# Attention row-block loop: order of exponentials, P-transpose splits, residuals and the last score block across ScalarE, VectorE and TensorE

A Trainium2 kernel in raw Bass, reviewed for correctness before it was run.

## The reference

~~~python
import numpy as np
import jax
import jax.numpy as jnp
def _softmax(x, axis=-1):
    return jax.nn.softmax(x, axis=axis)
def _gelu(x):
    return jax.nn.gelu(x, approximate=True)
def _silu(x):
    return jax.nn.silu(x)
def _sigmoid(x):
    return jax.nn.sigmoid(x)
def _layernorm(x, axis=-1, eps=1e-05):
    m = jnp.mean(x, axis=axis, keepdims=True)
    v = jnp.var(x, axis=axis, keepdims=True)
    return (x - m) / jnp.sqrt(v + eps)
def _scatter_add(tgt, idx, src, axis=0):
    return tgt.at[idx].add(src)
def _segment_sum(src, seg, n):
    return jax.ops.segment_sum(src, seg, n)
kernel_name = 'mk_seq_preln_d1_jaxref_r4_d938a2'
def setup_inputs(seed: int=0):
    np.random.seed(seed)
    _w = jnp.asarray
    def _L0_attn_setup():
        import jax, jax.numpy as jnp
        import numpy as np
        H = 1024
        D = H // 4
        key = jax.random.key(seed)
        k1, k2, k3, k4, k5 = jax.random.split(key, 5)
        x = jax.random.normal(k1, (4, 1024, H), dtype=jnp.float32)
        s_in = 1.0 / np.sqrt(H)
        Wqkv = jax.random.normal(k2, (H, 3 * D), dtype=jnp.float32) * s_in
        bqkv = jax.random.normal(k3, (3 * D,), dtype=jnp.float32) * 0.01
        Wo = jax.random.normal(k4, (D, H), dtype=jnp.float32) * (1.0 / np.sqrt(D))
        bo = jax.random.normal(k5, (H,), dtype=jnp.float32) * 0.01
        return {'x': x, 'Wqkv': Wqkv, 'bqkv': bqkv, 'Wo': Wo, 'bo': bo}
    _L0_attn_in = _L0_attn_setup()
    def _L0_ffn_setup():
        import jax, jax.numpy as jnp
        import numpy as np
        HID, INT, LAT, NE, K = (1024, 2048, 512, 8, 2)
        LN_EPS = 1e-05
        def _layernorm(x, gamma, beta):
            mu = jnp.mean(x, axis=-1, keepdims=True)
            var = jnp.var(x, axis=-1, keepdims=True)
            return (x - mu) * jax.lax.rsqrt(var + LN_EPS) * gamma + beta
        key = jax.random.key(seed)
        ks = jax.random.split(key, 8)
        s = lambda d: 1.0 / np.sqrt(d)
        return {'hidden_states': jax.random.normal(ks[0], (4, 512, HID), jnp.float32), 'gate_w': jax.random.normal(ks[1], (HID, NE), jnp.float32) * s(HID), 'up_w': jax.random.normal(ks[2], (HID, INT), jnp.float32) * s(HID), 'down_w': jax.random.normal(ks[3], (INT, HID), jnp.float32) * s(INT), 'fc1_w': jax.random.normal(ks[4], (HID, LAT), jnp.float32) * s(HID), 'fc2_w': jax.random.normal(ks[5], (LAT, HID), jnp.float32) * s(LAT), 'expert_w': jax.random.normal(ks[6], (LAT, LAT), jnp.float32), 'ln_gamma': jnp.ones((HID,), jnp.float32), 'ln_beta': jnp.zeros((HID,), jnp.float32)}
    _L0_ffn_in = _L0_ffn_setup()
    _d = {'L0_attn_x': _L0_attn_in['x'], 'L0_attn_Wqkv': _L0_attn_in['Wqkv'], 'L0_attn_bqkv': _L0_attn_in['bqkv'], 'L0_attn_Wo': _L0_attn_in['Wo'], 'L0_attn_bo': _L0_attn_in['bo'], 'L0_ffn_gate_w': _L0_ffn_in['gate_w'], 'L0_ffn_up_w': _L0_ffn_in['up_w'], 'L0_ffn_down_w': _L0_ffn_in['down_w'], 'L0_ffn_fc1_w': _L0_ffn_in['fc1_w'], 'L0_ffn_fc2_w': _L0_ffn_in['fc2_w'], 'L0_ffn_expert_w': _L0_ffn_in['expert_w'], 'L0_ffn_ln_gamma': _L0_ffn_in['ln_gamma'], 'L0_ffn_ln_beta': _L0_ffn_in['ln_beta']}
    _x0 = _d['L0_attn_x']
    _d['L0_attn_x'] = jax.random.normal(jax.random.fold_in(jax.random.key(seed), 1), (2, 2048, 1024), dtype=_x0.dtype)
    del _x0
    return _d
def reference(L0_attn_x, L0_attn_Wqkv, L0_attn_bqkv, L0_attn_Wo, L0_attn_bo, L0_ffn_gate_w, L0_ffn_up_w, L0_ffn_down_w, L0_ffn_fc1_w, L0_ffn_fc2_w, L0_ffn_expert_w, L0_ffn_ln_gamma, L0_ffn_ln_beta):
    def _L0_attn_ref(x, Wqkv, bqkv, Wo, bo):
        import jax, jax.numpy as jnp
        import numpy as np
        H = 1024
        D = H // 4
        B, S, C = x.shape
        d = C // 4
        qkv = jnp.einsum('bsc,cf->bsf', x, Wqkv) + bqkv
        qkv = qkv.reshape(B, S, 3, d)
        q, k, v = (qkv[:, :, 0], qkv[:, :, 1], qkv[:, :, 2])
        scale = 1.0 / jnp.sqrt(jnp.float32(d)).astype(x.dtype)
        attn = jnp.einsum('bqd,bkd->bqk', q, k) * scale
        attn = jax.nn.softmax(attn, axis=-1)
        out = jnp.einsum('bqk,bkd->bqd', attn, v)
        return jnp.einsum('bqd,dc->bqc', out, Wo) + bo
    def _L0_ffn_ref(hidden_states, gate_w, up_w, down_w, fc1_w, fc2_w, expert_w, ln_gamma, ln_beta):
        import jax, jax.numpy as jnp
        import numpy as np
        HID, INT, LAT, NE, K = (1024, 2048, 512, 8, 2)
        LN_EPS = 1e-05
        def _layernorm(x, gamma, beta):
            mu = jnp.mean(x, axis=-1, keepdims=True)
            var = jnp.var(x, axis=-1, keepdims=True)
            return (x - mu) * jax.lax.rsqrt(var + LN_EPS) * gamma + beta
        logits = jnp.einsum('bsh,he->bse', hidden_states, gate_w)
        routing_weights, selected_experts = jax.lax.top_k(logits, K)
        h = jax.nn.relu(jnp.einsum('bsh,hi->bsi', hidden_states, up_w)) ** 2
        shared_out = jnp.einsum('bsi,ih->bsh', h, down_w)
        x_latent = jnp.einsum('bsh,hl->bsl', hidden_states, fc1_w)
        expert_out = jnp.einsum('bsl,lm->bsm', x_latent, expert_w)
        moe_out = expert_out * jnp.sum(routing_weights, axis=-1, keepdims=True)
        routed_out = jnp.einsum('bsl,lh->bsh', moe_out, fc2_w)
        return _layernorm(shared_out + routed_out, ln_gamma, ln_beta)
    x = L0_attn_x
    x = x + _L0_attn_ref(_layernorm(x, axis=-1), L0_attn_Wqkv, L0_attn_bqkv, L0_attn_Wo, L0_attn_bo)
    x = x + _L0_ffn_ref(_layernorm(x, axis=-1), L0_ffn_gate_w, L0_ffn_up_w, L0_ffn_down_w, L0_ffn_fc1_w, L0_ffn_fc2_w, L0_ffn_expert_w, L0_ffn_ln_gamma, L0_ffn_ln_beta)
    return x
_drawn_inputs = setup_inputs
def setup_inputs(seed=0):
    import zlib
    import numpy as np
    out = dict(_drawn_inputs(seed))
    spreads = {'L0_ffn_ln_gamma': (1.0, 0.2), 'L0_ffn_ln_beta': (0.0, 0.1)}
    factors = {'L0_attn_bqkv': 4.043, 'L0_attn_bo': 5.323}
    for name, (base, spread) in spreads.items():
        noise = np.random.default_rng([zlib.crc32(name.encode()), seed]).standard_normal(out[name].shape)
        drawn = base * np.exp(spread * noise) if base else spread * noise
        out[name] = jnp.asarray(drawn.astype(out[name].dtype))
    for name, factor in factors.items():
        out[name] = (out[name] * factor).astype(out[name].dtype)
    return out
~~~

## The kernel before

This version passed the check below.

Parts that the change does not touch are left out, as marked.

~~~python
from contextlib import ExitStack
import concourse.bass as bass
from concourse import mybir
ALU = mybir.AluOpType
ACT = mybir.ActivationFunctionType
AX = mybir.AxisListType
F32 = mybir.dt.float32
F32R = mybir.dt.float32r
I32 = mybir.dt.int32
H = 1024
S = 2048
NB = 2
KJ = 8
EPS = 1e-5
BASE = 1152
KB = 1024
NBK = 4
PER = 140
UP = (1, 2, 6, 3, 7, 5, 4)
DOWN = [(1, 2, 6, 3, 7, 4, 5)] * 3 + [(1, 2, 6, 7, 4, 5, 3)]
LAST = NBK * PER - 10
ORDER = (1, 0)
# ... lines 23 to 50 left out
def prep_steps():
    rate = [0.8] + [16 / 12] * 3 + [19 / 12] * 3 + [2]
    at, due, n = {}, 0.0, 0
    for c in range(8):
        for slot in range(12):
            at[c, slot] = []
            if c == 7 and slot == 4:
                at[c, slot], n = list(range(n, 120)), 120
            if slot < 8 and not (c or slot >= 5):
                continue
            due += rate[c]
# ... lines 62 to 77 left out
def layer(nc, x, wqkv, bqkv, wo, bo, gate, upw, down0, down1, expt, fc2, gamma, beta, quad_c,
          x1d, x2d, qd, kd, vd, e2d, ups, downs, out):
    ctx = ExitStack()
    with ctx:
        def sem(name):
            return ctx.enter_context(nc.semaphore(name))
# ... lines 84 to 89 left out
        ps = ctx.enter_context(nc.psum_tensor("ps", [128, 8, 512], F32))
# ... lines 91 to 131 left out
        XI = [sb("xi0", [128, 16, 256], 192), sb("xi1", [128, 16, 256], 172)]
        XT = [sb("xt0", [128, 512], 208), sb("xt1", [128, 512], 210), sb("xt2", [128, 512], 168),
# ... lines 134 to 182 left out
        STG = [("et", 0), ("f2", 0, 0), ("f2", 0, 1), ("et", 1), ("f2", 1, 0), ("f2", 1, 1), ("et", 2),
               ("f2", 2, 0), ("f2", 2, 1), ("f2", 3), ("et", 3), ("w", 1, 0), ("w", 2, 0), ("w", 1, 1),
               ("w", 2, 1), ("w", 0, 0), ("w", 0, 1)]
        STG_DVE = [("et", 0), ("f2", 0, 0), ("f2", 0, 1), ("f2", 1, 1), ("f2", 2, 1), ("et", 3)]
        SLAB_DVE = [(0, 0), (0, 1), (0, 2)] + [(c, 0) for c in range(1, 8)]
        SLABS = [(c, j) for c in range(8) for j in range(8)]
        PREP = prep_steps()
        PT_DVE = [(0, 1), (0, 3), (1, 0), (1, 2), (15, 0), (15, 2), (31, 0), (31, 2)]
        GS = range(32)
        PAIRS = range(16)
        QUARTERS = range(4)
        TURN = {K: [K + 3] for K in range(LAST - 3)}
        for i, s in enumerate((41, 43, 45, 47, 49, 51, 53, 58, 59, 60)):
            TURN.setdefault(LAST - 60 + s, []).append(LAST + i)
        WSEQ = [0, 1, 2] + [k for K in sorted(TURN) for k in TURN[K]]
        WAT = {K: i for i, K in enumerate(WSEQ)}
        W_DVE = [K for K in WSEQ if K >= LAST and K % 2]
        XKEYS = [(n, p, j) for n in range(NBK) for p in UP for j in range(4)]
        X_POOL = [k for k in XKEYS if k[0] == 0 and k[1] != 4]
        HOPS = [hop_order(n) for n in range(NBK)]
        HOPKEYS = [(n, i) for n in range(NBK) for _, i in HOPS[n]]
        H_POOL = [(n, i) for n in range(NBK - 1) for s, i in HOPS[n] if 36 <= s < 60 and s % 2 == 0]
        H_SUMS = {}
# ... lines 206 to 279 left out
        v_sbc = ev("v_sbc", [(n, u) for n in range(NBK) for u in range(2)])
        v_x = ev("v_x", [k for k in XKEYS if k not in X_POOL])
        v_xs = ev("v_xs", [(0, *k) for k in (("T3", 0), ("T2", 0), ("T3", 1), ("T2", 1), ("T4", 0), ("T4", 1))]
                  + [(n, name, i) for n in range(1, NBK) for name in ("T3", "T2", "T4", "T1") for i in range(2)])
# ... lines 284 to 286 left out
        v_hs = ev("v_hs", [k for n in range(NBK) for k in [(n, "S1", c) for c in range(10)]
                           + [(n, *k) for s in range(70) for k in H_SUMS[n, s] if n == NBK - 1]])
        v_hop = ev("v_hop", [k for k in HOPKEYS if k not in H_POOL])
        v_w = ev("v_w", W_DVE)
        def sums_of(n):
# ... lines 292 to 300 left out
        g_chain = Chain(sem("g_chain"))
        g_stg = ev("g_stg", [k for k in STG if k not in STG_DVE])
        g_norm = ev("g_norm", [0])
        g_slab = ev("g_slab", [k for k in SLABS if k not in SLAB_DVE])
        g_prep = ev("g_prep", [(i, k) for i in range(40) if i % 3 != 2 for k in range(3)])
        g_wo = ev("g_wo", [0])
        g_xadd = ev("g_xadd", GS, 1, 2)
        g_pt = ev("g_pt", [(g, u) for g in GS for u in QUARTERS if (g, u) not in PT_DVE])
        g_x2 = ev("g_x2", GS)
        g_w = ev("g_w", [K for K in WSEQ if K not in W_DVE])
        g_x = ev("g_x", X_POOL)
        g_xs = ev("g_xs", [(0, "T1", i) for i in range(2)])
# ... lines 313 to 462 left out
        def _(eng):
# ... lines 464 to 609 left out
            def fetch(i):
                if i >= len(WSEQ):
                    return
                K = WSEQ[i]
# ... lines 614 to 637 left out
            for g in range(2, 34):
                i, pc = g % 2, g // 2 - 1
                if i == 1 and g not in (17, 19, 33) and pc >= 1:
                    for k in range(2):
                        if pc - 1 not in (5, 6):
                            store2(pc - 1, k)
                if g == 15:
# ... lines 645 to 650 left out
                if i == 0:
                    if g in (16, 32):
                        xload(pc)
                    if pc >= 1 and pc - 1 != 6:
                        store1(pc - 1)
                    if g not in (16, 32):
                        xload(pc)
                    if g < 32 and g != 16:
# ... lines 659 to 701 left out
            for n in range(NBK):
# ... lines 703 to 729 left out
                for s in range(70):
                    if not (fin and s >= 63):
                        turnover(PER * n + 70 + s)
                    if not fin:
                        if s < 4:
                            w.wait_ge(*p_up[n, 69])
# ... lines 736 to 780 left out
        def _(eng):
# ... lines 782 to 795 left out
            def slab_hi(c, j):
# ... lines 797 to 800 left out
                eng.copy(hi, src).then_inc(*a_slab.up((c, j)))
            def exps(g):
                w.wait_ge(*v_nm[g])
                if g:
# ... lines 805 to 811 left out
            def pt_hi(g):
                for u in range(4):
# ... lines 814 to 821 left out
                    eng.copy(hi, src).then_inc(*a_pt.up((g, u)))
            def at_hi(C, d):
                hi, _, src = at_parts(d)
                w.wait_ge(*p_pv[C, d])
# ... lines 826 to 862 left out
                eng.copy(hi, src).then_inc(*a_hop.up((n, i)))
            def turnover(K):
                for k in TURN.get(K, ()):
                    w_hi(k)
            def squared(n, s):
                if s == 0:
                    return
                p, c = UP[(s - 1) // 10], (s - 1) % 10
                if p == 2 and n == 0:
                    q, ready = "11", v_up[n, 2, c]
                elif p == 5 and c < 6:
                    q, ready = "22", v_up[n, 5, c]
                elif p == 5:
                    q, ready = "21", v_up[n, 5, c, "21"]
                else:
                    return
                h = hq[q][:, c, :]
                w.wait_ge(*ready)
                eng.activation(h, h, ACT.Relu).then_inc(*a_relu.up())
                w.wait_ge(*a_relu.now())
                eng.activation(h, h, ACT.Square).then_inc(*a_act.up((n, q, c)))
            for k in STG[:15]:
                stage_hi(k)
            for lt in range(2):
                e2_evac(lt)
            for j in range(2):
                slab_hi(0, j)
            for c in range(8):
                for j in range(8):
                    if j == 0:
                        slab_hi(c, 2)
                    if j + 3 < 8:
                        slab_hi(c, j + 3)
                    if c == 0 and j == 0:
                        for lt in range(2, 4):
                            e2_evac(lt)
                        for lt in range(2):
                            e2_store(lt)
                    if c == 0 and j == 2:
                        for lt in range(2, 4):
                            e2_store(lt)
                    if c == 0 and j in (3, 4):
                        stage_hi(("w", 0, j - 3))
                for ct in (2, 3, 0, 1):
                    hi, _, src = qk_parts(c, ct)
                    if ct >= 2 and c >= 4:
                        w.wait_ge(*d_ksp[c - 4])
                    if ct >= 2 and c == 0:
                        w.wait_ge(*d_e2[3])
                    if ct < 2 and c:
                        w.wait_ge(*d_qsp[c - 1])
                    w.wait_ge(*p_qk[c, ct])
                    eng.activation(hi, src, ACT.Identity, bias=bias[:, ct:ct + 1], scale=1.0).then_inc(*a_qk.up((c, ct)))
                for t in range(4):
                    if c < 7 and t == 3:
                        for j in range(2):
                            slab_hi(c + 1, j)
                    hi, _, src = v_parts(c, t)
                    w.wait_ge(*p_v[c, t, 7])
                    if c >= 4:
                        w.wait_ge(*d_vsp[c - 4])
                    if c == 0:
                        w.wait_ge(*d_e2[3])
                    eng.copy(hi, src).then_inc(*a_v.up((c, t)))
                    if c == 7 and t <= 1:
                        exps(t)
            pt_hi(0)
            for g in range(2, 34):
                pc = g // 2 - 1
                if g == 17:
                    at_hi(pc, 1)
                if g == 2:
                    pt_hi(1)
                    exps(2)
                    w.wait_ge(*d_wo[0])
                    w.wait_ge(*p_v[7, 3, 7])
                    eng.copy(woh[:, :, :], wos[:, :, :]).then_inc(*a_wo.up(0))
                elif g < 32 and g not in (16, 18):
                    if g % 2 and g != 17:
                        exps(g)
                        at_hi(pc, 1)
                    elif g % 2:
                        exps(g)
                    if g not in (15, 31):
                        pt_hi(g - 1)
                    if g % 2 == 0:
                        exps(g)
                if g in (16, 32):
                    pt_hi(g - 1)
                if g % 2 == 0:
                    if g == 18:
                        pt_hi(17)
                        exps(18)
                    if g == 32:
                        w.wait_ge(*p_s[31, 3])
                        for j in range(4):
                            x_hi(0, 1, j)
                    at_hi(pc, 0)
                    if g == 32:
                        w_hi(0)
                    if g == 16:
                        exps(16)
                else:
                    if g == 33:
                        at_hi(pc, 1)
                        w_hi(1)
                        w_hi(2)
                    if g in (15, 31):
                        pt_hi(g - 1)
            for n in range(NBK):
                fin = n == NBK - 1
                for s in range(70):
                    turnover(PER * n + s)
                    squared(n, s)
                    if s < 10:
                        w.wait_ge(*p_up[n, s])
                        eng.copy(hq["12"][:, s, :], ps[:, up_bank(n, s), :]).then_inc(*a_e.up((n, s)))
                    if n == 0:
                        if 5 <= s < 9:
                            w.wait_ge(*p_pv[14, 1])
                            x_hi(0, 2, s - 5)
                        if 14 <= s < 18:
                            x_hi(0, 6, s - 14)
                    elif 10 <= s < 14:
                        w.wait_ge(*v_t2[n, 1, 7])
                        x_hi(n, 6, s - 10)
                    if s in (19, 21, 23, 25):
                        if n:
                            w.wait_ge(*p_dn[n - 1, 69, 3])
                        else:
                            for i in range(2):
                                w.wait_ge(*d_x2[i][30 + i])
                                w.wait_ge(*d_x1[i][30 + i])
                                w.wait_ge(*g_x2[30 + i])
                        x_hi(n, 3, (s - 19) // 2)
                    if 31 <= s < 35:
                        w.wait_ge(*p_up[n, 29])
                        x_hi(n, 7, s - 31)
                    if 40 <= s < 44:
                        w.wait_ge(*p_up[n, 39])
                        x_hi(n, 5, s - 40)
                    if 50 <= s < 54:
                        w.wait_ge(*p_up[n, 49])
                        x_hi(n, 4, s - 50)
                    if s >= 67:
                        hop_hi(n, s - 67)
                for s in range(70):
                    if fin and s >= 63:
                        break
                    turnover(PER * n + 70 + s)
                    if s == 9:
                        for t in range(4):
                            w.wait_ge(*p_dn[n, 9, t])
                            if n:
                                w.wait_ge(*v_fin[n - 1, 7])
                            w.wait_ge(*v_t2[0, 1, 7])
                            eng.copy(oq["oe"][:, t, :], ps[:, t, :]).then_inc(*a_oe.up((n, t)))
                    for at, i in HOPS[n]:
                        if at == s:
                            hop_hi(n, i)
                    if not fin:
                        if s in (51, 53, 55, 57):
                            for c in (8, 9):
                                w.wait_ge(*hop_at(n, 7, c))
                            x_hi(n + 1, 1, (s - 51) // 2)
                        if s in (60, 62, 64, 66):
                            for c in (8, 9):
                                w.wait_ge(*hop_at(n, 4, c))
                            w.wait_ge(*h_sum(n, "S1", 9))
                            w.wait_ge(*h_sum(n, "S3", 9))
# ... lines 1033 to 1040 left out
                    if fin and s == 62:
                        for t in (6, 7):
                            for hh in range(2):
# ... lines 1044 to 1046 left out
                                eng.activation(z, z, ACT.Copy, scale=rst3[:, t:t + 1]).then_inc(*a_fin.up((t, hh)))
                if not fin:
                    continue
            n = NBK - 1
# ... lines 1051 to 1068 left out
        def _(eng):
# ... lines 1070 to 1169 left out
            def neg_max(g):
# ... lines 1171 to 1175 left out
                eng.tensor_scalar(nm[:, 0:1], nm[:, 4:5], -1.0 / 16, None, ALU.mult).then_inc(*v_nm.up(g))
            def turn_p(g, kb):
                w.wait_ge(*a_exp[g, kb])
                if g:
# ... lines 1180 to 1191 left out
            def pt_low(g, u):
                low(pt_parts(g, u), a_pt[g, u], v_pt.up((g, u)))
            def at_low(C, d):
                low(at_parts(d), a_at[C, d], v_at.up((C, d)))
            def residual(C, u):
                i, hh = divmod(u, 2)
                g, cols = 2 * C + i, slice(512 * hh, 512 * hh + 512)
# ... lines 1199 to 1364 left out
            def down_evac(n, p):
# ... lines 1366 to 1368 left out
                elif p == 6:
                    down_sum(n, 6, "oe", "oe", ALU.add, a_oe[n, 3])
                elif p == 3 and not fin:
                    down_sum(n, 3, "ox", "oe", ALU.add, v_o[n, 6, "oe", 3], g_x2[30], g_x2[31], d_x1[0][30], d_x1[1][31])
                elif p == 7:
# ... lines 1374 to 1452 left out
            for c in range(8):
# ... lines 1454 to 1472 left out
                        if j == 0:
                            stats1(c + 1, 5, 10)
                        if j == 1:
                            aggr1(c + 1, stats1(c + 1, 10, 16), 0, 16)
                        if j == 3:
                            diff1(c + 1)
                        if j == 5:
                            rstd1(c + 1)
                        if j == 6:
                            norm1(c + 1, range(8))
                        if j == 7:
                            norm1(c + 1, range(8, 16))
                    prep(c, j)
                    if c == 1 and j == 5:
                        w.wait_ge(*d_gate[0])
                        eng.tensor_tensor(gst[:, 1, 0:4, :], gst[:, 0, 0:4, :], gst[:, 0, 4:8, :], ALU.add)
                        eng.tensor_scalar(gst[:, 1, 4:8, :], gst[:, 0, 0:4, :], -1.0, None, ALU.mult
                                          ).then_inc(*v_g.up(0))
                if c == 0:
                    w.wait_ge(*d_cst[0])
                    for d in range(2):
                        eng.tensor_copy(bvb[:, d, :], bias[:, 4 + d:5 + d].to_broadcast([128, 128])).then_inc(*v_bvb.up(0))
                for ct in (2, 3, 0, 1):
                    hi, lo, src = qk_parts(c, ct)
                    w.wait_ge(*a_qk[c, ct])
                    eng.scalar_tensor_tensor(lo, src, bias[:, ct:ct + 1], hi.bitcast(F32), ALU.add, ALU.subtract
                                             ).then_inc(*v_qk.up((c, ct)))
                for t in range(4):
                    if c < 7 and t == 3:
                        slab_low(c + 1, 0)
                    low(v_parts(c, t), a_v[c, t], v_v.up((c, t)))
                    if c < 7 and t < 2:
                        turn1(c + 1, 2 * t)
                        turn1(c + 1, 2 * t + 1)
                    if c < 6 and t == 3:
                        stats1(c + 2, 0, 5)
                    prep(c, 8 + t)
                    if c == 7 and t == 1:
                        w.wait_ge(*p_bob[0])
                        w.wait_ge(*d_bo[0])
                        eng.tensor_tensor(bob[:, :], ps[:, 6:8, :].rearrange("p a b -> p (a b)"), bob[:, :], ALU.add
                                          ).then_inc(*v_bob.up(0))
                    if c == 7 and t <= 1:
                        for kb in range(4):
                            row_max(t, kb)
                        neg_max(t)
                        for kb in range(4):
                            turn_p(t, kb)
                        sums(t)
            for u in (1, 3):
                pt_low(0, u)
            for g in range(2, 34):
                pc = g // 2 - 1
                if g == 17:
                    at_low(pc, 1)
                if g < 32 and g not in (16, 18):
                    if g == 2:
                        for u in (0, 2):
                            pt_low(1, u)
                    for u in range(4):
                        row_max(g, u)
                        if g % 2 and g >= 5 and g not in (17, 19) and u == 0:
                            ln2(g // 2 - 2, 14)
                    neg_max(g)
                if g in (16, 32):
                    for u in (0, 2):
                        pt_low(g - 1, u)
                if g == 18:
                    for u in range(4):
                        turn_p(17, u)
                    sums(17)
                if g % 2 == 0:
                    for u in range(5):
                        if pc >= 1 and u < 4:
                            residual(pc - 1, u)
                        if u and g < 32 and g not in (16, 18):
                            turn_p(g, u - 1)
                    if pc >= 1:
                        ln2(pc - 1, 0, 1)
                    if g == 18:
                        for u in range(4):
                            row_max(g, u)
                            ln2(pc - 1, 2 + u)
                        neg_max(g)
                        for u in range(4):
                            turn_p(g, u)
                        ln2(pc - 1, *range(6, 15))
                    elif pc >= 1:
                        ln2(pc - 1, *range(2, 14))
                    at_low(pc, 0)
                    if g == 16:
                        for u in range(4):
                            row_max(g, u)
                            if u == 0:
                                ln2(pc - 1, 14)
                        neg_max(g)
                        for u in range(4):
                            turn_p(g, u)
                else:
                    if g < 32 and g != 17:
                        for u in range(4):
                            turn_p(g, u)
                    if g == 33:
                        ln2(14, 14)
                    if g != 17:
                        at_low(pc, 1)
                if g < 32 and g != 17:
                    sums(g)
                if g == 31:
                    w.wait_ge(*p_s[31, 3])
                    for j in range(4):
                        turn2(0, 0, j)
            for u in range(4):
                residual(15, u)
            for n in range(NBK):
                fin = n == NBK - 1
                for s in range(70):
                    w_low(PER * n + s)
                    if s >= 10:
                        up_evac(n, s)
                    if n == 0:
                        if 5 <= s < 9:
                            turn2(0, 0, s - 1)
                        if s < 4:
                            ln2(15, *range(4 * s, min(4 * s + 4, 15)))
                        if s in (10, 11):
                            w.wait_ge(*p_up[0, 9])
                            for j in range(4):
                                turn2(0, 1, 4 * s - 40 + j)
                        if s in (12, 13):
                            x_add(0, "T3", s - 12)
                            x_add(0, "T2", s - 12)
                        if s in (15, 16):
                            x_add(0, "T4", s - 15)
                    else:
                        if s in (1, 2):
                            x_add(n, "T3", s - 1)
                        if s in (3, 4):
                            x_add(n, "T2", s - 3)
                        if s in (5, 6):
                            x_add(n, "T4", s - 5)
                        if 10 <= s < 14:
                            x_low(n, 6, s - 10)
                        tail(n - 1, s)
                    if s in (13, 45):
                        top2(n, s // 45, 0)
                    if 26 <= s < 33:
                        top2(n, 0, s - 25)
                    if 49 <= s < 56:
                        top2(n, 1, s - 48)
                    if n:
                        if s in (19, 21, 23, 25):
                            x_low(n, 3, (s - 19) // 2)
                        if 31 <= s < 35:
                            x_low(n, 7, s - 31)
                        if s in (36, 37):
                            x_add(n, "T1", s - 36)
                        if 40 <= s < 44:
                            x_low(n, 5, s - 40)
                    if 50 <= s < 54:
                        x_low(n, 4, s - 50)
                    if 57 <= s < 67:
                        h_add(n, "S1", s - 57)
                    if s >= 67:
                        hop_low(n, s - 67)
                for s in range(63 if fin else 70):
                    w_low(PER * n + 70 + s)
                    if s % 10 == 9:
                        down_evac(n, DOWN[n][s // 10])
                    for at, i in HOPS[n]:
                        if at == s:
                            hop_low(n, i)
# ... lines 1645 to 1657 left out
                    if 21 <= s < 25:
                        stats3(n, s - 21, 0)
                    if 60 <= s < 64 and not fin:
                        stats3(n, 4 + s - 60, 0)
                    if 50 <= s < 54 and fin:
# ... lines 1663 to 1728 left out
        def _(eng):
# ... lines 1730 to 1836 left out
            for g in range(2, 34):
                pc = g // 2 - 1
                if g % 2 and 5 <= g < 32 and g not in (17, 19):
                    norm2(g // 2 - 2, 0)
                    norm2(g // 2 - 2, 1)
                if g % 2 and g not in (17, 31, 33):
                    xadd(pc)
                if g == 2:
                    pt_low(1, 1, 3)
                elif g < 32 and g not in (15, 16, 18, 31):
                    pt_low(g - 1, *range(4))
                if g in (17, 33):
# ... lines 1849 to 1875 left out
            for n in range(NBK):
# ... lines 1877 to 1906 left out
                for s in range(63 if fin else 70):
                    turnover(PER * n + 70 + s)
                    for at, i in HOPS[n]:
                        if at == s and (n, i) in g_hop:
                            low(hop_parts(n, i), a_hop[n, i], g_hop.up((n, i)))
                    if not fin:
                        for name, c in H_SUMS[n, s]:
                            h_add(n, name, c)
# ... lines 1915 to 1957 left out
        def _(eng):
# ... lines 1959 to 2001 left out
            for k in range(4):
                e2_part(k, 3, 1)
            def s_unit(g, kb):
                C, i = divmod(g, 2)
                if kb == 0:
# ... lines 2007 to 2017 left out
            for c in range(8):
# ... lines 2019 to 2034 left out
                for t in range(4):
# ... lines 2036 to 2058 left out
                        ins.then_inc(*p_bob.up(0))
                    if c == 7 and t <= 1:
                        for u in range(4):
                            s_unit(t, u)
            def pv(C, d):
                src = pt[C % 2]
                if C == 0:
                    w.wait_ge(*v_bob[0])
                elif C in (7, 15):
                    w.wait_ge(*v_at[C - 1, d])
                else:
                    w.wait_ge(*v_stt[C - 1, 3 * d])
                w.wait_ge(*(v_v[7, 3] if C < 8 else d_vl[d][0]))
                for u in range(4):
                    for i in range(2):
                        w.wait_ge(*pt_lo(2 * C + i, u))
                    for k in range(4 * u, 4 * u + 4):
                        ins = mm3(ps[:, 6 + d, 0:256], vv[0][:, d, k, :], vv[1][:, d, k, :], src[0][:, k, :],
                                  src[1][:, k, :], k == 0, k == 15)
                ins.then_inc(*p_pv.up((C, d)))
            freed = {4: v_v[7, 2], 5: v_v[7, 3]}
            def wo_half(C, u, d):
                i, hh = divmod(u, 2)
                w.wait_ge(*g_wo[0])
                if u < 2:
                    w.wait_ge(*v_at[C, d])
                rws, cols = slice(128 * i, 128 * i + 128), slice(512 * hh, 512 * hh + 512)
                ins = mm3(ps[:, wo_bank(C, u), :], aT[0][:, d, rws], aT[1][:, d, rws], woh[:, d, cols], wol[:, d, cols],
                          d == 0, d == 1)
                if d == 1:
                    ins.then_inc(*p_wo.up((C, u)))
            def wo_free(C, u):
                bank = wo_bank(C, u)
                if bank in (2, 3):
                    w.wait_ge(*a_exp[2 * C + 3, bank])
                elif bank in (4, 5):
                    w.wait_ge(*freed[bank])
                    freed[bank] = v_stt[C, u]
                else:
                    w.wait_ge(*v_at[C, bank - 6])
            def wo_unit(C, u):
                if u == 0:
                    wo_free(C, 0)
                    wo_free(C, 1)
                    for d in range(2):
                        for v in range(2):
                            wo_half(C, v, d)
                if u >= 2:
                    wo_free(C, u)
                    for d in range(2):
                        wo_half(C, u, d)
            def up_mm(n, s):
                bank, p = up_bank(n, s), UP[s // 10]
                wv = [a[:, :].rearrange("p (j c) -> p j c", j=4) for a in w_of(PER * n + s)]
                hi, lo = xop_of(n, p)
                w.wait_ge(*w_lo(PER * n + s))
                if s >= 7:
                    w.wait_ge(*up_freed(n, s - 7))
                elif n == 0:
                    w.wait_ge(*(a_exp[31, s] if s < 4 else v_stt[15, (0, 1, 3)[s - 4]]))
                elif s < 3:
                    w.wait_ge(*v_o[n - 1, 4, "o21", s])
                else:
                    w.wait_ge(*v_o[n - 1, 5, "oe", s - 3])
                for j in range(4):
                    w.wait_ge(*x_lo(n, p, j))
                    ins = mm3(ps[:, bank, :], wv[0][:, j, :], wv[1][:, j, :], hi[:, j, :], lo[:, j, :], j == 0, j == 3)
                ins.then_inc(*p_up.up((n, s)))
            for g in range(2, 34):
                pc = g // 2 - 1
                if g == 17:
                    pv(pc, 1)
                if g < 32 and g not in (16, 18):
                    for u in range(4):
                        s_unit(g, u)
                if g % 2 == 0:
                    if pc >= 1:
                        for u in range(4):
                            wo_unit(pc - 1, u)
                    if g == 18:
                        for u in range(4):
                            s_unit(g, u)
                    pv(pc, 0)
                    if g == 16:
                        for u in range(4):
                            s_unit(g, u)
                elif g != 17:
                    pv(pc, 1)
            up_mm(0, 0)
            for u in range(4):
                wo_unit(15, u)
            def gate_shares(n, u):
                w.wait_ge(*v_g[0])
                if u:
                    for j in range(4):
                        w.wait_ge(*x_lo(n, 7, j))
                    w.wait_ge(*v_m8[n, 0])
                else:
                    w.wait_ge(*v_t2[n, 0, 7])
                    w.wait_ge(*(v_o[n - 1, 4, "o21", 3] if n else v_stt[15, 2]))
                for k, src in enumerate((xq[1, 1], xq[0, 1]) if u else (xq[0, 0], xq[1, 0])):
                    for j in range(4):
                        ins = eng.matmul(ps[32 * j:32 * j + 8, 7, :], gst[:, u, 4 * k + j, :], src[:, j, :],
                                         start=k == 0, stop=k == 1, tile_position=(0, 32 * j))
                ins.then_inc(*p_top.up((n, u)))
            def gate_sum(n, u):
                w.wait_ge(*v_lt[n, u])
                eng.matmul(ps[:, 7, 0:128].rearrange("p (a b) -> p a b", b=8), quad[:, :], sx[:, :, 0:8], start=True,
                           stop=True).then_inc(*p_lg.up((n, u)))
            def down_freed(n, i, t):
                if i >= 2:
                    p = DOWN[n][i - 2]
                    last = {2: "o11", 6: "oe", 3: "ox", 7: "ox" if n == NBK - 1 else "oe", 4: "o21", 5: "oe"}
                    return a_oe[n, t] if p == 1 else v_o[n, p, last[p], t]
                bank = 4 * i + t
                if bank == 7:
                    return v_m8[n, 1]
                return up_freed(n, 63 + (bank if n == 0 else (bank - 4) % 7))
            def down_mm(n, s, ts):
                i, c = divmod(s, 10)
                hh, hl = hslot(n, s)
                ah, al = w_of(PER * n + 70 + s)
                w.wait_ge(*w_lo(PER * n + 70 + s))
                w.wait_ge(*hop_lo(n, s))
                for t in ts:
                    if c == 0:
                        w.wait_ge(*down_freed(n, i, t))
                    tk = slice(128 * t, 128 * t + 128)
                    ins = mm3(ps[:, 4 * (i % 2) + t, :], hh[:, tk], hl[:, tk], ah[:, :], al[:, :], c == 0, c == 9)
                    if c == 9 or t == ts[-1]:
                        ins.then_inc(*p_dn.up((n, s, t)))
            for n in range(NBK):
                for s in range(70):
                    if n or s:
                        up_mm(n, s)
                    if s in (0 if n else 9, 43):
                        gate_shares(n, int(s == 43))
                    if s in (23, 47):
                        gate_sum(n, s // 47)
                for s in range(63 if n == NBK - 1 else 70):
                    down_mm(n, s, range(4))
            for ts in ((0, 1), (2,), (3,)):
                for s in range(63, 70):
                    down_mm(NBK - 1, s, ts)
def kernel(**inputs):
    import numpy as _np
    import concourse.bacc as _bacc
    from concourse import mybir as _mybir
    from concourse.bass_utils import run_bass_kernel_spmd as _run
    v = {k: _np.asarray(a) for k, a in inputs.items()}
    def interleave(w):
        n = w.shape[1]
        return w.reshape(4, 8, 32, n).transpose(0, 2, 1, 3).reshape(128, 8, n)
    wq = interleave(v["L0_attn_Wqkv"])
    wq = _np.concatenate([wq[:, :, 512:], wq[:, :, :512]], axis=2)
    up = interleave(_np.concatenate([v["L0_ffn_up_w"], v["L0_ffn_fc1_w"]], axis=1))
    dn = v["L0_ffn_down_w"]
    lay = {
# ... lines 2217 to 2229 left out
        "quad": (_np.tile(_np.eye(32), (4, 4)) / 4).astype(_np.float32),
# ... lines 2231 to 2233 left out
    for name, a in lay.items():
        a = _np.ascontiguousarray(a)
        arrays[f"in_{name}_dram"] = a
        args.append(nc.dram_tensor(f"in_{name}_dram", a.shape, _mybir.dt.from_np(a.dtype), kind="ExternalInput").ap())
    f32 = _mybir.dt.float32
    for name, shape in (("x1d", (4096, 1024)), ("x2d", (4096, 1024)), ("qd", (16, 128, 2, 2, 256)),
                        ("kd", (2, 4, 128, 1024)), ("vd", (2, 2, 128, 16, 128)), ("e2d", (4, 128, 2, 512)),
                        ("ups", (10, 128, 4, 512)), ("downs", (10, 128, 4, 512))):
        args.append(nc.dram_tensor(name, shape, f32, kind="Internal").ap())
    args.append(nc.dram_tensor("out_0_dram", v["L0_attn_x"].shape, f32, kind="ExternalOutput").ap())
# ... lines 2244 to 2247 left out
~~~

## The change

The change shortens the softmax critical path in the attention loop. ScalarE issues `exps(g)` ahead of the hi-split `pt_hi(g - 1)` in even trips as well, so score banks are released sooner. VectorE groups the four `turn_p(g, u)` between two pairs of residuals. For the last pair of row blocks, TensorE computes the scores of block 31 before `pv(14, 0)`, and the evacuation of that product moves behind the exponentials of block 31 on both ScalarE and VectorE.

~~~diff
--- before.py
+++ after.py
@@ -931,23 +931,21 @@
                 pc = g // 2 - 1
                 if g == 17:
                     at_hi(pc, 1)
                 if g == 2:
+                    exps(2)
                     pt_hi(1)
-                    exps(2)
                     w.wait_ge(*d_wo[0])
                     w.wait_ge(*p_v[7, 3, 7])
                     eng.copy(woh[:, :, :], wos[:, :, :]).then_inc(*a_wo.up(0))
                 elif g < 32 and g not in (16, 18):
+                    exps(g)
+                    if g == 31:
+                        at_hi(pc, 0)
                     if g % 2 and g != 17:
-                        exps(g)
                         at_hi(pc, 1)
-                    elif g % 2:
-                        exps(g)
                     if g not in (15, 31):
                         pt_hi(g - 1)
-                    if g % 2 == 0:
-                        exps(g)
                 if g in (16, 32):
                     pt_hi(g - 1)
                 if g % 2 == 0:
                     if g == 18:
@@ -956,9 +954,10 @@
                     if g == 32:
                         w.wait_ge(*p_s[31, 3])
                         for j in range(4):
                             x_hi(0, 1, j)
-                    at_hi(pc, 0)
+                    if g != 30:
+                        at_hi(pc, 0)
                     if g == 32:
                         w_hi(0)
                     if g == 16:
                         exps(16)
@@ -1541,13 +1540,17 @@
                     for u in range(4):
                         turn_p(17, u)
                     sums(17)
                 if g % 2 == 0:
-                    for u in range(5):
-                        if pc >= 1 and u < 4:
-                            residual(pc - 1, u)
-                        if u and g < 32 and g not in (16, 18):
-                            turn_p(g, u - 1)
+                    if pc >= 1:
+                        residual(pc - 1, 0)
+                        residual(pc - 1, 1)
+                    if g < 32 and g not in (16, 18):
+                        for u in range(4):
+                            turn_p(g, u)
+                    if pc >= 1:
+                        residual(pc - 1, 2)
+                        residual(pc - 1, 3)
                     if pc >= 1:
                         ln2(pc - 1, 0, 1)
                     if g == 18:
                         for u in range(4):
@@ -1558,9 +1561,10 @@
                             turn_p(g, u)
                         ln2(pc - 1, *range(6, 15))
                     elif pc >= 1:
                         ln2(pc - 1, *range(2, 14))
-                    at_low(pc, 0)
+                    if g != 30:
+                        at_low(pc, 0)
                     if g == 16:
                         for u in range(4):
                             row_max(g, u)
                             if u == 0:
@@ -1568,8 +1572,10 @@
                         neg_max(g)
                         for u in range(4):
                             turn_p(g, u)
                 else:
+                    if g == 31:
+                        at_low(pc, 0)
                     if g < 32 and g != 17:
                         for u in range(4):
                             turn_p(g, u)
                     if g == 33:
@@ -2127,9 +2133,9 @@
             for g in range(2, 34):
                 pc = g // 2 - 1
                 if g == 17:
                     pv(pc, 1)
-                if g < 32 and g not in (16, 18):
+                if g < 31 and g not in (16, 18):
                     for u in range(4):
                         s_unit(g, u)
                 if g % 2 == 0:
                     if pc >= 1:
@@ -2137,8 +2143,11 @@
                             wo_unit(pc - 1, u)
                     if g == 18:
                         for u in range(4):
                             s_unit(g, u)
+                    if g == 30:
+                        for u in range(4):
+                            s_unit(31, u)
                     pv(pc, 0)
                     if g == 16:
                         for u in range(4):
                             s_unit(g, u)
~~~

## The check

The check is the build for the chip, then a run in the instruction-level simulator with its race detector on. The run must end, and the outputs must be finite and agree with the reference within bounds. The ways it can end:

A. it passes
B. a data race: two accesses to the same memory (SBUF, PSUM or DRAM) that nothing orders, a PSUM bank conflict among them
C. a semaphore race: a wait that different increments can meet, or an increment or clear that is not ordered with a wait and can change what the wait sees
D. deadlock or hang: instructions wait on each other for ever, whether the build finds the cycle, the simulator stops, or the run times out
E. NaN or inf turns up in an output or on the way
F. wrong values: finite, but they differ from the reference by more than the check allows
G. a read of memory that was never written or still holds another tile's data, or an access out of bounds
H. the build refuses the kernel: no space, an operand or instruction that the hardware rules do not allow, or a check of the builder such as low-precision accumulation
I. the chip stops the program with an error

## The review, before the run

The kernel synchronises by hand, so each reordering must be checked against what the other queues wait for. Every engine runs its own queue in program order.

**ScalarE against VectorE, trip g = 2. This place deserves the least trust.**
- ScalarE used to run `pt_hi(1)` and then `exps(2)`. It now runs `exps(2)` first.
- `exps(2)` opens with `w.wait_ge(*v_nm[g])`. That event is raised only by `neg_max(2)` on VectorE, through `.then_inc(*v_nm.up(g))`. It is the third increment of `v_nm`; blocks 0 and 1 gave two inside the c == 7 trip.
- VectorE at g = 2 does not begin with the row maxima. It begins with `if g == 2: for u in (0, 2): pt_low(1, u)`, and only then runs `row_max(2, u)` and `neg_max(2)`. No hunk touches these lines.
- `pt_low(1, 0)` is `low(pt_parts(g, u), a_pt[g, u], v_pt.up((g, u)))`, so it needs `a_pt[1, 0]`. `PT_DVE` does assign (1, 0) and (1, 2) to VectorE.
- `a_pt[1, 0]` is the fifth increment of `a_pt`. `pt_hi(0)`, ahead of the loop, gives four. The fifth comes from `pt_hi(1)`, which now stands behind `exps(2)` in the ScalarE queue.

The cycle is: ScalarE waits for `v_nm` = 3, VectorE must first pass `a_pt` = 5, and ScalarE raises that only after its own wait. No other engine increments either event.

The rest of the machine stops behind it. GpSimd's `pt_low(1, 1, 3)` also needs `a_pt`. TensorE's `pv(0, 0)` needs `pt_lo(1, u)`. With the old order, `pt_hi(1)` depended only on turns of block 1 that VectorE had already issued, so the cycle did not exist.

**Other even trips.** For g = 4, 6 and so on, VectorE starts directly with `row_max(g, u)`, and the low halves of block g - 1 belong to GpSimd. Running `exps(g)` before `pt_hi(g - 1)` is already the order of odd trips. `v_nm[g]` follows `turn_p(g - 1, ·)` and `sums(g - 1)` in VectorE order. Trips 16, 18 and 32 keep their own branches. No cycle found.

**Residual grouping.** `turn_p(g, ·)` needs `a_exp[g, kb]` and the halves of block g - 1. None of these needs `residual(pc - 1, 2)` or `residual(pc - 1, 3)`. TensorE's `wo_unit(pc - 1, u)` comes before `pv(pc, 0)` and does not wait for those turns. `v_stt` keys still rise in order, and `pv(pc, 1)` still finds `v_stt[pc - 1, 3]` raised in the even trip.

**Scores of block 31 in trip 30.** They use the same C = 15 query as block 30. Their banks should be freed by `exps(30)`, which does not need `pv(14, 0)`. `p_s` order stays 30 then 31. The block-14 output projection still waits for `a_exp[2 * C + 3, bank]`, which is block 31, on banks 2 and 3.

**Deferred `at_hi(14, 0)` and `at_low(14, 0)`.** Both move to trip 31 with pc = 14 and stay ahead of d = 1, so `a_at` and `v_at` keep their key order. Bank 6 is next written by `pv(15, 0)`, which waits for `v_at[14, 0]`. `aT` is overwritten only after `p_pv[14, 0]`, which follows `wo_unit(13, ·)` in TensorE order.

**Row-maximum scratch.** `row_max(31, 0)` still follows `turn_p(30, 3)`, which waited for `a_exp[30, 3]`. The bias of block 30 is not overwritten early.

**Shapes, dtypes, numerics.** No operand, tile or formula changes. Nothing here adds an unwritten read or an illegal operand.

The blocked waits sit on different engines and both counts are exact, so timing cannot rescue the run. It stops at the first trip of the attention loop, before any output is stored.

Chances: A 2%, B 2%, C 1%, D 93%, E 0.5%, F 0.5%, G 0.5%, H 0.5%, I 0%.

Forecast: D

## The result

The version deadlocked.

~~~text
DeadlockException: Deadlock detected!
simulate(): machine quiescent with 45 timeline(s) still parked — deadlock:
  core 0 I-11826: parked on SemWait { wait: SyncWait { sync_type: semaphore, id: 119, ant_name: Some("a_pt"), wait_mode: sem_ge_imm, wait_value: Some(6), wait_reg: None }, receive_overhead_ns: 35 }
  core 0 I-11828: parked on DeviceAcquire { device: Engine { engine: Pool, component: WAIT_STAGE }, role: OTHER, parts: DeviceParts { mask: 65535, mode: 0 } }
  core 0 I-11830: parked on DeviceAcquire { device: Engine { engine: Pool, component: WAIT_STAGE }, role: OTHER, parts: DeviceParts { mask: 65535, mode: 0 } }
  core 0 I-11832: parked on DeviceAcquire { device: Engine { engine: Pool, component: WAIT_STAGE }, role: OTHER, parts: DeviceParts { mask: 65535, mode: 0 } }
  core 0 I-15874: parked on DeviceAcquire { device: Engine { engine: PE, component: WAIT_STAGE }, role: OTHER, parts: DeviceParts { mask: 65535, mode: 0 } }
  core 0 I-15874: parked on SemWait { wait: SyncWait { sync_type: semaphore, id: 153, ant_name: Some("v_pt"), wait_mode: sem_ge_imm, wait_value: Some(3), wait_reg: None }, receive_overhead_ns: 29 }
  core 0 I-15875: parked on DeviceAcquire { device: Engine { engine: PE, component: WAIT_STAGE }, role: OTHER, parts: DeviceParts { mask: 65535, mode: 0 } }
  core 0 I-15876: parked on DeviceAcquire { device: Engine { engine: PE, component: WAIT_STAGE }, role: OTHER, parts: DeviceParts { mask: 65535, mode: 0 } }
  core 0 I-15877: parked on DeviceAcquire { device: Engine { engine: PE, component: WAIT_STAGE }, role: OTHER, parts: DeviceParts { mask: 65535, mode: 0 } }
  core 0 I-15878: parked on DeviceAcquire { device: Engine { engine: PE, component: WAIT_STAGE }, role: OTHER, parts: DeviceParts { mask: 65535, mode: 0 } }
  core 0 I-15879: parked on DeviceAcquire { device: Engine { engine: PE, component: WAIT_STAGE }, role: OTHER, parts: DeviceParts { mask: 65535, mode: 0 } }
  core 0 I-15880: parked on DeviceAcquire { device: Engine { engine: PE, component: WAIT_STAGE }, role: OTHER, parts: DeviceParts { mask: 65535, mode: 0 } }
  core 0 I-15881: parked on DeviceAcquire { device: Engine { engine: PE, component: WAIT_STAGE }, role: OTHER, parts: DeviceParts { mask: 65535, mode: 0 } }
  core 0 I-15887: parked on DeviceAcquire { device: Engine { engine: PE, component: WAIT_STAGE }, role: OTHER, parts: DeviceParts 
~~~

## The repair

A later version passed the same check. Against the failing version:

~~~diff
--- before.py
+++ after.py
@@ -926,20 +926,20 @@
                     eng.copy(hi, src).then_inc(*a_v.up((c, t)))
                     if c == 7 and t <= 1:
                         exps(t)
             pt_hi(0)
             for g in range(2, 34):
                 pc = g // 2 - 1
                 if g == 17:
                     at_hi(pc, 1)
                 if g == 2:
+                    pt_hi(1)
                     exps(2)
-                    pt_hi(1)
                     w.wait_ge(*d_wo[0])
                     w.wait_ge(*p_v[7, 3, 7])
                     eng.copy(woh[:, :, :], wos[:, :, :]).then_inc(*a_wo.up(0))
                 elif g < 32 and g not in (16, 18):
                     exps(g)
                     if g == 31:
                         at_hi(pc, 0)
                     if g % 2 and g != 17:
                         at_hi(pc, 1)
~~~

## Why

**The fault.** In ScalarE's attention loop the change swapped two lines under `if g == 2:`. `exps(2)` now precedes `pt_hi(1)`. VectorE's matching branch kept its order.

**The queues at g = 2, in code order.**
- ScalarE: `pt_hi(0)` ahead of the loop, then `exps(2)`, then `pt_hi(1)`.
- VectorE: `pt_low(0, 1)` and `pt_low(0, 3)` ahead of the loop, then `pt_low(1, 0)` and `pt_low(1, 2)`, then `row_max(2, u)`, then `neg_max(2)`.

**The waits.**
- `exps(2)` begins with `w.wait_ge(*v_nm[g])`. The printed increment for that key is in `neg_max(2)`: `.then_inc(*v_nm.up(g))`. Blocks 0 and 1 supplied the first two increments, so the wait is for the third.
- `pt_low(1, 0)` passes `a_pt[g, u]` to `low`. `pt_hi(0)` loops over `for u in range(4)` and gives four increments. The fifth is (1, 0), raised by `pt_hi(1)`.

ScalarE cannot reach `pt_hi(1)` before VectorE runs `neg_max(2)`. VectorE cannot reach `neg_max(2)` before ScalarE runs `pt_hi(1)`. Neither can advance.

**How this meets the tool's message.** The printed part shows two of the engines stopped behind the cycle.
- Pool is parked on `a_pt` with `wait_value: Some(6)`. At g = 2 GpSimd runs `pt_low(1, 1, 3)`, whose first key is (1, 1). Four increments from block 0, then (1, 0) and (1, 1), make 6.
- PE is parked on `v_pt` with `wait_value: Some(3)`. `PT_DVE` begins `(0, 1), (0, 3), (1, 0)`, so (1, 0) is the third `v_pt` increment. It is raised by the VectorE instruction that is itself blocked. TensorE meets this wait in `pv(0, 0)`, at u = 0, i = 1.

The listing breaks off before any ScalarE or VectorE wait is printed. That `v_nm` = 3 and `a_pt` = 5 are the two waits of the cycle is read from the code, not from the log.

**The repair.** It moves `pt_hi(1)` back in front of `exps(2)` and changes nothing else. `a_pt` can then reach 8 before ScalarE waits for `v_nm[2]`. VectorE passes `pt_low(1, 0)` and `pt_low(1, 2)`, computes the row maxima, and raises `v_nm`. This removes the cycle itself and does not merely quiet the checker.

**What had nothing to do with it.** The repaired version keeps these parts and passes:
- `exps(g)` first in even trips 4 to 14 and 20 to 30;
- the regrouped `residual` and `turn_p`;
- block 31's scores in trip 30;
- the deferred `at_hi(14, 0)` and `at_low(14, 0)`.

The early order does not close this cycle in those even trips because VectorE has no `pt_low(g - 1, ·)` ahead of `neg_max(g)` there. Trip 16 has one and keeps its own ScalarE branch; trip 32 has `pt_low(31, ·)` but no `neg_max`.

**Not settled.** Moving VectorE's `pt_low(1, 0)` and `pt_low(1, 2)` behind `neg_max(2)` should also break this cycle and would keep the early `exps(2)`. Not run.

## On a chip

On a chip this would hang too: the engines run their own instruction streams and meet only through semaphores, and neither `v_nm` nor `a_pt` can advance. This rests on the code and on the Trainium skill, whose architecture overview describes independent engines and whose "Debugging Trainium Hangs" names unsatisfiable semaphore waits as a cause of kernel hangs; no chip run is shown.

## The review in hindsight

The review was right, in letter and in cause. The deciding step was to set the ScalarE swap against VectorE's untouched branch: "VectorE at g = 2 does not begin with the row maxima." It then counted `a_pt`, four from `pt_hi(0)` and the fifth behind `exps(2)`. It also predicted that GpSimd's `pt_low(1, 1, 3)` and TensorE's `pv(0, 0)` would stop behind the cycle, and those are the two semaphore waits in the printed part of the log, at 6 and 3.

Its clearances of the other hunks agree with the later run, which kept them all and passed. One statement went further than the printed code: that in the old order "`pt_hi(1)` depended only on turns of block 1". Part of the body of `pt_hi` is left out, so the firmer ground there is that the earlier version passed.

## What to carry to other kernels

When an instruction moves ahead of another on one hand-synchronised engine, list what the overtaken instruction signals, then look on every other engine for a wait on that signal that stands ahead of the one feeding the moved instruction. Check the special first and last trips separately. Here the same reordering deadlocked at g = 2, where VectorE does split work before the row maxima, while the repaired version kept it in even trips 4 to 14 and 20 to 30 and passed.
